# A change to a kernel

A Trainium2 kernel in raw Bass. Each change is traced through the code before it is run; then its result is given, and at the end why.

## The inputs

From the reference program:

~~~python
kernel_name = 'mk_vit_tower_cls_d1_tok_img1024_r4_01a92c'
~~~

The reference program's inputs, by name, type and shape:

~~~text
x: float32 [16, 96, 96, 3]
cls_tok: float32 [1, 1, 256]
L0_tok_W_proj: float32 [256, 768]
L0_tok_b_proj: float32 [256]
L0_tok_pos_emb: float32 [36, 256]
L0_attn_Wq: float32 [256, 256]
L0_attn_Wk: float32 [256, 256]
L0_attn_Wv: float32 [256, 256]
L0_attn_Wo: float32 [256, 256]
L0_attn_bo: float32 [256]
L0_attn_betas: float32 [1, 4, 1, 1]
L0_attn_mem: float32 [4, 64, 64]
L0_attn_z: float32 [4, 64, 1]
L0_ffn_ln_gamma: float32 [256]
L0_ffn_ln_beta: float32 [256]
L0_ffn_router_w: float32 [8, 256]
L0_ffn_w12: float32 [8, 2048, 256]
L0_ffn_w3: float32 [8, 256, 1024]
~~~

## The kernel

This version passes the check below. Parts that the changes do not touch are left out, as marked.

~~~python
from contextlib import ExitStack
import numpy as np
import concourse.bass as bass
from concourse import mybir
F32 = mybir.dt.float32
F32R = mybir.dt.float32r
BF16 = mybir.dt.bfloat16
U32 = mybir.dt.uint32
ALU = mybir.AluOpType
ACT = mybir.ActivationFunctionType
AX_X = mybir.AxisListType.X
P = 128
D = 256
KD = D // P
IMAGES, SIDE, PATCH, CHANNELS = 16, 96, 16, 3
NPATCH = (SIDE // PATCH) ** 2
S = NPATCH + 1
T = IMAGES * S
KE = PATCH * PATCH * CHANNELS // P
IMG_PER_GROUP = P // S
G_ROWS = IMG_PER_GROUP * S
GROUPS = -(-T // G_ROWS)
ROWS = [min(G_ROWS, T - g * G_ROWS) for g in range(GROUPS)]
HEADS, HD = 4, 64
HALF = T // 2
EXPERTS, TOPK = 8, 2
F = 1024
FC = F // P
CAP = -(-T * TOPK * 5 // (4 * EXPERTS))
CW = 192
TAIL = CW - P
PAIRS = EXPERTS // 2
EPS = 1e-5
W12_PARTS = 4
W12_PART = KD * 2 * F // W12_PARTS
FAR = 4096.0
MASKED = -3.0e38
def vit_tower(nc, xT, wpT, pos_cls, bias_rows, wqkvoT, bo, betas, mem_diag, z4, gamma, beta, routerT, w12T, w3T,
              c_mask, c_before, c_ident, c_slots, c_token, c_dup, c_head, out):
    with ExitStack() as ctx:
        def sb(name, shape, dt=F32):
            return ctx.enter_context(nc.sbuf_tensor(name, shape, dt))
# ... lines 43 to 54 stand in the diff
        top = sb("top", [G_ROWS, GROUPS, 8])
        top_i = sb("top_i", [G_ROWS, GROUPS, 8], U32)
        top_f = sb("top_f", [G_ROWS, GROUPS, 8])
        hot0 = sb("hot0", [G_ROWS, GROUPS, EXPERTS])
        hot1 = sb("hot1", [G_ROWS, GROUPS, EXPERTS])
        hot = sb("hot", [G_ROWS, GROUPS, EXPERTS])
        place = sb("place", [G_ROWS, EXPERTS, GROUPS])
        gap = sb("gap", [G_ROWS, GROUPS])
        e1 = sb("e1", [G_ROWS, GROUPS])
        p0 = sb("p0", [G_ROWS, GROUPS])
        p1 = sb("p1", [G_ROWS, GROUPS])
        wt = sb("wt", [G_ROWS, EXPERTS, GROUPS])
        wt1 = sb("wt1", [G_ROWS, EXPERTS, GROUPS])
        info = sb("info", [G_ROWS, EXPERTS, GROUPS, 4], F32R)
        w12 = [sb(f"w12_{b}", [P, KD * 2 * F]) for b in range(2)]
        w3 = [sb(f"w3_{b}", [P, FC * D]) for b in range(2)]
        def split_buffers(b):
            return [sb(f"{n}_{b}", [P, size], F32R) for n, size in
                    (("w12_hi", KD * 2 * F), ("w12_lo", KD * 2 * F), ("w3_hi", FC * D), ("w3_lo", FC * D))]
        w_split = [split_buffers(0)]
# ... lines 75 to 80 stand in the diff
        mask_bf = sb1("mask_bf", [G_ROWS, G_ROWS], BF16)
        mask = sb1("mask", [G_ROWS, G_ROWS])
        before = sb1("before", [G_ROWS, G_ROWS])
        ones = sb1("ones", [G_ROWS, G_ROWS])
        x_flat = sb1("x_flat", [P, GROUPS * KE * G_ROWS])
# ... lines 86 to 91 left out
        wp_sb = sb1("wp_sb", [P, KE, D])
        w_sb = sb1("w_sb", [P, 4, KD, D])
        bo_b = sb1("bo_b", [G_ROWS, D])
        gamma_b = sb1("gamma_b", [G_ROWS, D])
        beta_b = sb1("beta_b", [G_ROWS, D])
        router_sb = sb1("router_sb", [P, KD, EXPERTS])
# ... lines 98 to 103 left out
        h = sb1("h", [G_ROWS, GROUPS, D])
        hn = sb1("hn", [G_ROWS, GROUPS, D])
        hnT = sb1("hnT", [P, KD, T])
        v_sb = sb1("v_sb", [G_ROWS, GROUPS, D])
        qT = sb1("qT", [P, 2, T])
        kT = sb1("kT", [P, 2, T])
        qneg = sb1("qneg", [P, 2, T])
        sqT = sb1("sqT", [P, 2, T])
# ... lines 112 to 114 left out
        denT = sb1("denT", [2 * HEADS, T], F32R)
# ... lines 116 to 123 left out
        xnT = sb1("xnT", [P, 2, KD, G_ROWS])
# ... lines 125 to 129 left out
        rstd1 = sb1("rstd1", [G_ROWS, GROUPS])
        rstd2 = sb1("rstd2", [G_ROWS, GROUPS])
        minus_half = sb1("minus_half", [G_ROWS, 1])
        dense.close()
# ... lines 134 to 148 stand in the diff
        in_pos = sem("in_pos")
        pos_done = sem("pos_done")
        in_attn = sem("in_attn")
        in_ffn = sem("in_ffn")
# ... lines 153 to 189 left out
        h2_stored = sem("h2_stored")
# ... lines 191 to 208 left out
        pick_done = sem("pick_done")
        gather_done = sem("gather_done")
        xb_done = sem("xb_done")
        slots_in_psum = sem("slots_in_psum")
# ... lines 213 to 218 stand in the diff
        w3_hi_done = sem("w3_hi_done")
# ... lines 220 to 226 stand in the diff
        scattered = [sem(f"scattered{n}") for n in range(4)]
        def cols(g):
            return slice(g * G_ROWS, g * G_ROWS + ROWS[g])
        WIDE = [(m, n) for m in range(2) for n in range(2)]
        def half(n):
            return slice(n * HALF, (n + 1) * HALF)
        S_BANK = ((0, 1), (2, 3))
        PT_BANK = 4
        PV_BANK, WO_BANK = 5, 6
        ROUTER_BANK = 7
        PLACE_BANK = 3
        block = ctx.enter_context(nc.Block())
# ... lines 239 to 245 stand in the diff
            sp.sem_inc(hid_lo_done, 4)
            for g in range(GROUPS):
                sp.dma_start(x_sb[:, g, :, :], xT[g]).then_inc(in_x[g], 16)
                if g == 0:
                    sp.dma_start(pos[:, :], pos_cls).then_inc(in_pos, 16)
                    sp.dma_start(bias[:, :], bias_rows).then_inc(in_pos, 16)
            sp.dma_start(mask[:, :], c_mask).then_inc(in_attn, 16)
            sp.dma_start(bo_b[:, :], bo.partition_broadcast(G_ROWS)).then_inc(in_attn, 16)
            sp.dma_start(gate[:, :], betas.partition_broadcast(G_ROWS)).then_inc(in_attn, 16)
            sp.dma_start(z_sb[:, :, :], z4).then_inc(in_attn, 16)
            sp.dma_start(mem_bd[:, :, :], mem_diag).then_inc(in_attn, 16)
            sp.dma_start(head_rows[:, :, :], c_head).then_inc(in_attn, 16)
            for b in range(2):
                sp.dma_start(w12[b][:, :], w12T[b]).then_inc(w12_in[b], 16)
                sp.dma_start(w3[b][:, :], w3T[b]).then_inc(w3_in[b], 16)
                if b == 0:
                    sp.dma_start(gamma_b[:, :], gamma.partition_broadcast(G_ROWS)).then_inc(in_ffn, 16)
                    sp.dma_start(beta_b[:, :], beta.partition_broadcast(G_ROWS)).then_inc(in_ffn, 16)
                    sp.dma_start(router_sb[:, :, :], routerT).then_inc(in_ffn, 16)
                    sp.dma_start(before[:, :], c_before).then_inc(in_ffn, 16)
                    sp.dma_start(slot_iota[:, :], c_slots.partition_broadcast(G_ROWS)).then_inc(in_ffn, 16)
                    sp.dma_start(expert_iota[:, :], c_slots[0:EXPERTS].partition_broadcast(G_ROWS)).then_inc(in_ffn, 16)
                    sp.dma_start(token_plus1[:, :], c_token).then_inc(in_ffn, 16)
                    sp.dma_start(dup_far[:, :], c_dup).then_inc(in_ffn, 16)
            for g in range(GROUPS):
                sp.wait_ge(h2_done, g + 1)
                sp.dma_start(out[g * G_ROWS:g * G_ROWS + ROWS[g], :], h2[0:ROWS[g], g, :]).then_inc(h2_stored, 16)
            with sp.Fori(1, PAIRS) as i:
                for b in range(2):
                    sp.wait_ge(w12_lo_done[0], 4 * i + 2 * (b + 1) - 4)
                    sp.wait_ge(w12_lo_done[1], 4 * i + 2 * (b + 1) - 4)
                    sp.dma_start(w12[b][:, :], w12T[bass.ds(2 * i + b, 1)].rearrange("o p n -> (o p) n")).then_inc(w12_in[b], 16)
                    sp.wait_ge(w3_lo_done, 2 * i + b + 1 - 2)
                    sp.dma_start(w3[b][:, :], w3T[bass.ds(2 * i + b, 1)].rearrange("o p n -> (o p) n")).then_inc(w3_in[b], 16)
            for n in range(4):
                sp.wait_ge(scattered[n], 16 * PAIRS)
            sp.wait_ge(h2_stored, 16 * GROUPS)
        @block.tensor
        def _(pe):
            E_BANK, T_BANK, V_BANK = (0, 1), (2, 3), (4, 5)
            def embed(g):
# ... lines 287 to 291 left out
                o = bank[E_BANK[g % 2]][0:R, 0:D]
                pe.wait_ge(in_x[g], 16)
                for k in range(KE):
                    mm = pe.matmul(o, x_sb[:, g, k, 0:R], wp_sb[:, k, :], start=(k == 0), stop=(k == KE - 1))
                mm.then_inc(embed_done, 1)
            def turn_hn(g):
# ... lines 298 to 303 left out
                for k in range(KD):
                    tr = pe.transpose(bank[T_BANK[g % 2]][:, k * P:k * P + R], hn[0:R, g, k * P:(k + 1) * P], ident[0:R, 0:R])
                tr.then_inc(hnT_in_psum, 1)
            def value(g):
# ... lines 308 to 313 left out
                for k in range(KD):
                    mm = pe.matmul(bank[V_BANK[g % 2]][0:R, 0:D], hnT[:, k, cols(g)], w_sb[:, 2, k, :],
                                   start=(k == 0), stop=(k == KD - 1))
                mm.then_inc(v_in_psum, 1)
# ... lines 318 to 324 left out
            QK_BANK = (0, 1, 6, 7)
            pe.wait_ge(h_copied, GROUPS)
            for which in range(2):
                for n, (m, hf) in enumerate(WIDE):
                    if which == 1:
                        pe.wait_ge(q_done, n + 1)
                    for k in range(KD):
                        mm = pe.matmul(bank[QK_BANK[n]][:, 0:HALF], w_sb[:, which, k, m * P:(m + 1) * P],
                                       hnT[:, k, half(hf)], start=(k == 0), stop=(k == KD - 1))
                    mm.then_inc(qk_in_psum, 1)
            def memory_den():
                pe.wait_ge(v_done, GROUPS)
                for g in range(GROUPS):
                    R = ROWS[g]
                    for m in range(2):
                        if g == 0 or cols(g - 1).stop <= HALF < cols(g).stop:
                            pe.wait_ge(sq_done, (1 if g == 0 else 2) + 2 * m)
                        mm = pe.matmul(bank[4][0:R, g * HEADS:(g + 1) * HEADS], sqT[:, m, cols(g)], z_sb[:, m, :],
                                       start=(m == 0), stop=(m == 1))
                mm.then_inc(den_in_psum, 1)
# ... lines 345 to 362 left out
            def score(g):
# ... lines 364 to 369 left out
                for hd in range(HEADS):
                    rows = slice(HD * (hd % 2), HD * (hd % 2) + HD)
                    mm = pe.matmul(bank[S_BANK[g % 2][hd % 2]][0:R, (hd // 2) * R:(hd // 2 + 1) * R], qT[rows, hd // 2, cols(g)],
                                   kT[rows, hd // 2, cols(g)], start=False, stop=True, skip_group_check=True)
                mm.then_inc(s_in_psum, 1)
# ... lines 375 to 384 left out
            def attend(g):
# ... lines 386 to 389 left out
                for hd in range(HEADS):
                    rows = slice(HD * (hd % 2), HD * (hd % 2) + HD)
                    mm = pe.matmul(bank[PV_BANK][rows, (hd // 2) * R:(hd // 2 + 1) * R],
                                   v_sb[0:R, g, hd * HD:(hd + 1) * HD], probsT[0:R, g % 2, hd, 0:R], start=True, stop=True)
                mm.then_inc(pv_done, 1)
            def project(g):
# ... lines 396 to 399 left out
                for k in range(2):
                    mm = pe.matmul(bank[WO_BANK][0:R, 0:D], aoT[:, g % 2, k, 0:R], w_sb[:, 3, k, :],
                                   start=(k == 0), stop=(k == 1))
                mm.then_inc(wo_done, 1)
            def turn_xn(g):
# ... lines 405 to 408 left out
                for k in range(KD):
                    tr = pe.transpose(bank[ROUTER_BANK][:, k * P:k * P + R], xn[0:R, g, k * P:(k + 1) * P], ident[0:R, 0:R])
                tr.then_inc(xnT_in_psum, 1)
            def route(g):
                R = ROWS[g]
                pe.wait_ge(xnT_done, g + 1)
                for k in range(KD):
                    mm = pe.matmul(bank[ROUTER_BANK][0:R, 2 * P:2 * P + EXPERTS], xnT[:, g % 2, k, 0:R],
                                   router_sb[:, k, :], start=(k == 0), stop=(k == KD - 1))
                mm.then_inc(logits_in_psum, 1)
# ... lines 419 to 430 left out
            for g in range(GROUPS - 1):
                later = GROUPS - 1 - g
                pe.matmul(bank[PLACE_BANK][0:G_ROWS, (g + 1) * EXPERTS:GROUPS * EXPERTS].rearrange("p (g e) -> p g e", e=EXPERTS),
                          ones[:, :], hot[:, g:g + 1, :].broadcast_to([G_ROWS, later, EXPERTS]),
                          start=(g == 0), stop=False, skip_group_check=True)
            pe.wait_ge(hot_done, 2)
            mm = pe.matmul(bank[PLACE_BANK][0:G_ROWS, 0:GROUPS * EXPERTS], before[:, :],
                           hot[:, :, :].rearrange("p g e -> p (g e)"), start=False, stop=True, skip_group_check=True)
            mm.then_inc(count_done, 1)
            def gather(i, b):
                pe.wait_ge(pick_done, 2 * (2 * i + b) + 1)
                for k in range(KD):
                    for part, x in enumerate((xn_hi, xn_lo)):
                        for g in range(GROUPS):
                            if k == 0 and part == 0 and g == GROUPS // 2:
                                pe.wait_ge(pick_done, 2 * (2 * i + b) + 2)
                            R = ROWS[g]
                            mm = pe.matmul(bank[4 + k][:, part * CW:(part + 1) * CW], x[0:R, g, k * P:(k + 1) * P],
                                           pick[0:R, g, :], start=(g == 0), stop=(g == GROUPS - 1))
                    mm.then_inc(gather_done, 1)
            def slot_info(i, b):
                for s in range(2):
                    o = bank[5][:, 2 * CW + 4 * s:2 * CW + 4 * s + 4]
                    for g in range(GROUPS):
                        R = ROWS[g]
                        mm = pe.matmul(o, pick[0:R, g, s * TAIL:s * TAIL + P],
# ... lines 457 to 509 stand in the diff
            act.dma_start(ident[:, :], c_ident).then_inc(in_ident, 16)
            act.dma_start(w_sb[:, :, :, :], wqkvoT).then_inc(in_attn, 16)
            def copy_hnT(g):
                R = ROWS[g]
                act.wait_ge(hnT_in_psum, g + 1)
                act.activation(hnT[:, :, cols(g)], bank[2 + g % 2][:, 0:2 * P].rearrange("p (k c) -> p k c", k=KD)[:, :, 0:R],
                               ACT.Copy).then_inc(hnT_done, 1)
            def copy_v(g):
                R = ROWS[g]
                act.wait_ge(v_in_psum, g + 1)
                act.activation(v_sb[0:R, g, :], bank[4 + g % 2][0:R, 0:D], ACT.Copy).then_inc(v_done, 1)
# ... lines 521 to 526 left out
            act.activation(gate[:, :], gate[:, :], ACT.Exp, scale=-1.0).then_inc(gate_exp, 1)
            QK_BANK = (0, 1, 6, 7)
            for n, (m, hf) in enumerate(WIDE):
                act.wait_ge(qk_in_psum, n + 1)
                act.activation(qT[:, m, half(hf)], bank[QK_BANK[n]][:, 0:HALF], ACT.Copy).then_inc(q_done, 1)
                act.wait_ge(qneg_done, n + 1)
                act.activation(qneg[:, m, half(hf)], qneg[:, m, half(hf)], ACT.Exp).then_inc(qexp_done, 1)
            for n, (m, hf) in enumerate(WIDE):
                act.wait_ge(qk_in_psum, 4 + n + 1)
                act.activation(kT[:, m, half(hf)], bank[QK_BANK[n]][:, 0:HALF], ACT.Copy).then_inc(k_done, 1)
            def split_w12(i, b, parts):
                for n in parts:
                    if n == 0:
                        act.wait_ge(w12_in[b], 16 * i + 16)
                    piece = slice(n * W12_PART, (n + 1) * W12_PART)
                    act.activation(w_split[b][0][:, piece], w12[b][:, piece], ACT.Copy).then_inc(w12_hi_done, 1)
# ... lines 543 to 551 left out
            def copy_probsT(g):
# ... lines 553 to 556 left out
                act.activation(probsT[0:R, g % 2, :, 0:R], bank[PT_BANK][0:R, 0:HEADS * R].rearrange("p (h c) -> p h c", h=HEADS),
                               ACT.Copy).then_inc(pT_done, 1)
            def split_xn(g):
                R = ROWS[g]
                act.wait_ge(xn_done, g + 1)
                act.activation(xn_hi[0:R, g, :], xn[0:R, g, :], ACT.Copy).then_inc(xn_hi_done, 1)
            def copy_xnT(g):
# ... lines 564 to 567 left out
                act.activation(xnT[:, g % 2, :, 0:R], bank[ROUTER_BANK][:, 0:2 * P].rearrange("p (k c) -> p k c", k=KD)[:, :, 0:R],
                               ACT.Copy).then_inc(xnT_done, 1)
            split_w12(0, 0, (0, 1))
            softmax(0)
            act.wait_ge(denT_in_psum, 1)
            first = GROUPS // 2 * G_ROWS
            act.activation(denT[:, 0:first], bank[4][0:2 * HEADS, 0:first], ACT.Copy).then_inc(denT_done, 1)
            act.activation(denT[:, first:T], bank[5][0:2 * HEADS, 0:T - first], ACT.Copy).then_inc(denT_done, 1)
            for n in range(len(WIDE)):
# ... lines 577 to 579 left out
                act.activation(memgate[:, n % 2, :], bank[4 + n % 2][:, 0:HALF], ACT.Copy).then_inc(memgate_done, 1)
            for t in range(GROUPS + 7):
# ... lines 582 to 584 left out
                if t in (2, 3):
                    split_w12(0, 0, (t,))
            act.wait_ge(gap_done, 1)
            act.activation(e1[:, :], gap[:, :], ACT.Exp).then_inc(e1_done, 1)
            def take_tokens(i, b):
                for k in range(KD):
# ... lines 591 to 621 stand in the diff
            def then(ins):
                steps[0] += 1
                ins.then_inc(dve_step, 1)
                dve.wait_ge(dve_step, steps[0])
            dve.memset(minus_half[:, :], -0.5).then_inc(consts_set, 1)
            dve.memset(ones[:, :], 1.0)
            dve.wait_ge(in_ident, 16)
            dve.tensor_copy(ident_bf[:, :], ident[0:G_ROWS, 0:G_ROWS])
# ... lines 630 to 635 left out
            def norm1(g):
                R = ROWS[g]
                dve.wait_ge(rstd1_done, g + 1)
                dve.tensor_scalar(hn[0:R, g, :], h[0:R, g, :], mv1[0:R, g, 0:1], rstd1[0:R, g:g + 1],
                                  ALU.subtract, ALU.mult).then_inc(hn_done, 1)
            for g in range(GROUPS):
# ... lines 642 to 645 left out
                dve.tensor_tensor(h[0:R, g, :], bank[g % 2][0:R, 0:D], pos[0:R, :], ALU.add).then_inc(h_copied, 1)
# ... lines 647 to 649 left out
                dve.tensor_scalar(var1[0:R, g:g + 1], mv1[0:R, g, 1:2], EPS, None, ALU.add).then_inc(var1_done, 1)
# ... lines 651 to 655 left out
            then(dve.tensor_scalar(gate[:, :], gate[:, :], 1.0, None, ALU.add))
            then(dve.reciprocal(gate[:, :], gate[:, :]))
            then(dve.tensor_scalar(keep[:, :], gate[:, :], -1.0, 1.0, ALU.mult, ALU.add))
            for n, (m, hf) in enumerate(WIDE):
                dve.wait_ge(q_done, n + 1)
                dve.tensor_scalar(qneg[:, m, half(hf)], qT[:, m, half(hf)], 0.0, None, ALU.min).then_inc(qneg_done, 1)
            for n, (m, hf) in enumerate(WIDE):
                dve.wait_ge(qexp_done, n + 1)
                dve.scalar_tensor_tensor(out=sqT[:, m, half(hf)], in0=qT[:, m, half(hf)], scalar=0.0,
                                         in1=qneg[:, m, half(hf)], op0=ALU.max, op1=ALU.add).then_inc(sq_done, 1)
            def row_max(g):
# ... lines 667 to 672 left out
                dve.tensor_scalar(negmax[0:R, g, :], negmax[0:R, g, :], -1.0, None, ALU.mult).then_inc(max_done, 1)
            def memory_den():
# ... lines 675 to 677 left out
                dve.tensor_scalar(den2[:, 0:full], bank[4][0:G_ROWS, 0:full], 1e-6, None, ALU.add)
                then(dve.tensor_scalar(den2[0:ROWS[-1], full:full + HEADS], bank[4][0:ROWS[-1], full:full + HEADS], 1e-6, None, ALU.add))
# ... lines 680 to 682 left out
                dve.tensor_tensor(den_split[:, :, 1, :], den[:, :, :], den_split[:, :, 0, :].bitcast(F32),
                                  ALU.subtract).then_inc(den_done, 1)
            def memory_part(n, m, hf):
                dve.wait_ge(memgate_done, n + 1)
                dve.tensor_tensor(memT[:, m, half(hf)], bank[6 + n % 2][:, 0:HALF], memgate[:, n % 2, :], ALU.mult).then_inc(mem_done, 1)
            def normalise(g):
# ... lines 689 to 691 left out
                then(dve.tensor_tensor(psums[0:R, g, :], psums[0:R, g, :], keep[0:R, :], ALU.mult))
                dve.tensor_tensor(probs[0:R, g % 2, :, 0:R], probs[0:R, g % 2, :, 0:R],
                                  psums[0:R, g, :].unsqueeze(2).broadcast_to([R, HEADS, R]), ALU.mult).then_inc(pn_done, 1)
            def add_memory(g):
# ... lines 696 to 701 left out
                dve.tensor_tensor(aoT[:, g % 2, :, 0:R], bank[PV_BANK][:, 0:2 * R].rearrange("p (m c) -> p m c", m=2),
                                  memT[:, :, cols(g)], ALU.add).then_inc(ao_done, 1)
            def residual(g):
# ... lines 705 to 707 left out
                dve.tensor_tensor(h2[0:R, g, :], bank[WO_BANK][0:R, 0:D], h[0:R, g, :], ALU.add).then_inc(h2_done, 1)
                dve.wait_ge(h2_done, g + 1)
                then(dve.bn_stats(stats[0:R, g, :], h2[0:R, g, :]))
                then(dve.bn_aggr(mv2[0:R, g, :], stats[0:R, g, :]))
                dve.tensor_scalar(var2[0:R, g:g + 1], mv2[0:R, g, 1:2], 1.0 + EPS, EPS * EPS, ALU.mult, ALU.add).then_inc(var2_done, 1)
            def norm2(g):
# ... lines 714 to 716 left out
                then(dve.scalar_tensor_tensor(out=xg[0:R, g, :], in0=h2[0:R, g, :], scalar=mv2[0:R, g, 0:1],
                                              in1=gamma_b[0:R, :], op0=ALU.subtract, op1=ALU.mult))
                dve.wait_ge(rstd2_done, g + 1)
                dve.scalar_tensor_tensor(out=xn[0:R, g, :], in0=xg[0:R, g, :], scalar=rstd2[0:R, g:g + 1],
                                         in1=beta_b[0:R, :], op0=ALU.mult, op1=ALU.add).then_inc(xn_done, 1)
            def rank(g):
                R = ROWS[g]
                dve.wait_ge(logits_in_psum, g + 1)
                dve.tensor_scalar(logits[0:R, g, :], bank[ROUTER_BANK][0:R, 2 * P:2 * P + EXPERTS], 1e4, -1e4,
# ... lines 726 to 729 left out
            def choices(g0, g1):
                R, gs = ROWS[g0], slice(g0, g1)
                then(dve.tensor_copy(top_f[:, gs, :], top_i[:, gs, :]))
                hots = expert_iota[:, :].unsqueeze(1).broadcast_to([G_ROWS, g1 - g0, EXPERTS])
                dve.tensor_tensor(hot0[:, gs, :], hots, top_f[:, gs, 0:1].broadcast_to([G_ROWS, g1 - g0, EXPERTS]), ALU.is_equal)
                then(dve.tensor_tensor(hot1[:, gs, :], hots, top_f[:, gs, 1:2].broadcast_to([G_ROWS, g1 - g0, EXPERTS]), ALU.is_equal))
                dve.tensor_tensor(hot[0:R, gs, :], hot0[0:R, gs, :], hot1[0:R, gs, :], ALU.add).then_inc(hot_done, 1)
            def split_w12(i, b):
                for n in range(W12_PARTS // 2, W12_PARTS):
                    dve.wait_ge(w12_hi_done, W12_PARTS * (2 * i + b) + n + 1)
                    piece = slice(n * W12_PART, (n + 1) * W12_PART)
                    yield dve.tensor_tensor(w_split[b][1][:, piece], w12[b][:, piece], w_split[b][0][:, piece].bitcast(F32),
                                            ALU.subtract).then_inc(w12_lo_done[0], 1)
# ... lines 743 to 750 stand in the diff
                                      ALU.is_equal).then_inc(pick_done, 1)
# ... lines 752 to 758 stand in the diff
            for t in range(GROUPS + 7):
                for lag, stage in ((5, residual), (4, add_memory), (1, row_max), (6, rank), (5, norm2), (2, normalise)):
                    if 0 <= t - lag < GROUPS and not (stage == row_max and t - lag < 2):
                        stage(t - lag)
# ... lines 763 to 769 left out
            then(dve.scalar_tensor_tensor(out=place_gp, in0=bank[PLACE_BANK][0:G_ROWS, 0:GROUPS * EXPERTS].rearrange("p (g e) -> p g e", e=EXPERTS),
                                          scalar=1.0, in1=hot[:, :, :], op0=ALU.add, op1=ALU.mult))
            dve.tensor_scalar(place[:, :, :], place[:, :, :], -1.0, None, ALU.add).then_inc(place_done, 1)
            dve.wait_ge(place_done, 1)
            dve.wait_ge(xn_lo_done, GROUPS)
            choose(0, 0)
            dve.tensor_tensor(gap[:, :], top[:, :, 1], top[:, :, 0], ALU.subtract).then_inc(gap_done, 1)
            dve.wait_ge(e1_done, 1)
            then(dve.tensor_scalar(p0[:, :], e1[:, :], 1.0, 1e-12, ALU.add, ALU.add))
            then(dve.reciprocal(p0[:, :], p0[:, :]))
            then(dve.tensor_tensor(p1[:, :], p0[:, :], e1[:, :], ALU.mult))
            wt_gp = wt[:, :, :].rearrange("p e g -> p g e")
            wt1_gp = wt1[:, :, :].rearrange("p e g -> p g e")
            dve.tensor_tensor(wt_gp, hot0[:, :, :], p0[:, :].unsqueeze(2).broadcast_to([G_ROWS, GROUPS, EXPERTS]), ALU.mult)
            then(dve.tensor_tensor(wt1_gp, hot1[:, :, :], p1[:, :].unsqueeze(2).broadcast_to([G_ROWS, GROUPS, EXPERTS]), ALU.mult))
            then(dve.tensor_tensor(wt[:, :, :], wt[:, :, :], wt1[:, :, :], ALU.add))
            dve.tensor_copy(info[:, :, :, 0], token_plus1[:, :].unsqueeze(1).broadcast_to([G_ROWS, EXPERTS, GROUPS]))
            then(dve.tensor_copy(info[:, :, :, 1], wt[:, :, :]))
            dve.tensor_tensor(info[:, :, :, 2], wt[:, :, :], info[:, :, :, 1].bitcast(F32), ALU.subtract).then_inc(info_done, 1)
            def slots(i, b):
                step = 4 * (2 * i + b)
                dve.wait_ge(slots_in_psum, 2 * i + b + 1)
# ... lines 792 to 801 stand in the diff
                dve.wait_ge(slots_stage, step + 3)
# ... lines 803 to 835 stand in the diff
            pool.tensor_tensor(pos[:, :], pos[:, :], bias[:, :], ALU.add).then_inc(pos_done, 1)
            pool.wait_ge(consts_set, 1)
            for g in range(GROUPS):
                R = ROWS[g]
                pool.wait_ge(var1_done, g + 1)
                pool.tensor_tensor(rstd1[0:R, g:g + 1], var1[0:R, g:g + 1], minus_half[0:R, :], ALU.pow).then_inc(rstd1_done, 1)
            pool.wait_ge(in_attn, 112)
            for g in range(GROUPS):
# ... lines 844 to 863 stand in the diff
                    pool.wait_ge(var2_done, t + 1)
                    pool.tensor_tensor(rstd2[0:R, t:t + 1], var2[0:R, t:t + 1], minus_half[0:R, :], ALU.pow).then_inc(rstd2_done, 1)
                if t >= 1:
                    split_xn(t - 1)
            def scatter(e, s):
# ... lines 869 to 884 stand in the diff
    mask = np.where(seen, 0, MASKED).astype(np.float32)
    before = (q[:, None] < q[None, :]).astype(np.float32)
    slots = np.arange(CW, dtype=np.float32)
    slots[CAP:] = -2 - np.arange(CW - CAP)
    token = np.minimum(q[:, None] + G_ROWS * np.arange(GROUPS)[None, :] + 1, T).astype(np.float32)
    dup = np.zeros((P, 2), np.float32)
    dup[:P - TAIL, 1] = FAR
# ... lines 892 to 894 left out
    return [mask, before, np.eye(P, dtype=np.float32), slots, token, dup, head.reshape(2 * HEADS, 2, P)]
def kernel(x, cls_tok, L0_tok_W_proj, L0_tok_b_proj, L0_tok_pos_emb, L0_attn_Wq, L0_attn_Wk, L0_attn_Wv, L0_attn_Wo,
# ... lines 897 to 904 left out
    tokens = np.pad(patches, ((0, 0), (1, 0), (0, 0))).reshape(T, -1)
    tokens = np.pad(tokens, ((0, GROUPS * G_ROWS - T), (0, 0))).reshape(GROUPS, G_ROWS, KE, P)
# ... lines 907 to 912 left out
    for n in range(HEADS):
        rows = slice(n % 2 * HD, (n % 2 + 1) * HD)
        mem_diag[rows, n // 2, rows] = mem[n]
        z4[rows, n // 2, n] = z[n, :, 0]
    weights = [np.asarray(w).T for w in (L0_attn_Wq, L0_attn_Wk, L0_attn_Wv, L0_attn_Wo)]
    arrays = [
        tokens.transpose(0, 3, 2, 1),
        to_partitions(np.asarray(L0_tok_W_proj).T, KE),
        np.tile(image_rows, (IMG_PER_GROUP, 1)),
        np.tile(bias_rows, (IMG_PER_GROUP, 1)),
        np.stack([to_partitions(w, KD) for w in weights], axis=1),
        np.asarray(L0_attn_bo), np.asarray(L0_attn_betas).reshape(HEADS), mem_diag, z4,
        np.asarray(L0_ffn_ln_gamma), np.asarray(L0_ffn_ln_beta),
        to_partitions(np.asarray(L0_ffn_router_w).T, KD),
        np.asarray(L0_ffn_w12).transpose(0, 2, 1).reshape(EXPERTS, KD, P, 2 * F).transpose(0, 2, 1, 3).reshape(EXPERTS, P, -1),
        np.asarray(L0_ffn_w3).transpose(0, 2, 1).reshape(EXPERTS, FC, P, D).transpose(0, 2, 1, 3).reshape(EXPERTS, P, -1),
# ... lines 929 to 931 left out
    for n, a in enumerate(arrays):
# ... lines 933 to 935 left out
    args.append(nc.dram_tensor("out", (T, D), F32, kind="ExternalOutput").ap())
    vit_tower(nc, *args)
    r = run_bass_kernel_spmd(nc, [inputs], core_ids=[0])
    return r.results[0]["out"].reshape(IMAGES, S, D)
~~~

## The check

Each version is built for the chip and then run in the instruction-level simulator with its race detector on. The run must end, and the outputs must be finite and agree with the reference within bounds. A version can fail by a data race, a semaphore race, a deadlock, NaN or inf, wrong values, a read of memory that it has not written, or a refusal by the build. The simulator fills memory that was never written with NaN and refuses most reads of bytes that still belong to an earlier tile.

## Change 1, to the kernel above

~~~diff
--- before.py
+++ after.py
@@ -43,12 +43,11 @@
         def sem(name):
             return ctx.enter_context(nc.semaphore(name))
         bank = [ctx.enter_context(nc.psum_tensor(f"bank{i}", [P, 512], F32)) for i in range(8)]
-        ident = sb("ident", [P, P])
         slot_iota = sb("slot_iota", [G_ROWS, CW])
         expert_iota = sb("expert_iota", [G_ROWS, EXPERTS])
         token_plus1 = sb("token_plus1", [G_ROWS, GROUPS])
         dup_far = sb("dup_far", [P, 2])
-        h2 = sb("h2", [G_ROWS, GROUPS, D])
+        h2 = sb("h2", [P, GROUPS, D])
         xn_hi = sb("xn_hi", [G_ROWS, GROUPS, D], F32R)
         xn_lo = sb("xn_lo", [G_ROWS, GROUPS, D], F32R)
         logits = sb("logits", [G_ROWS, GROUPS, EXPERTS])
@@ -75,6 +74,7 @@
         dense = ExitStack()
         def sb1(name, shape, dt=F32):
             return dense.enter_context(nc.sbuf_tensor(name, shape, dt))
+        ident = sb1("ident", [P, P])
         pos = sb1("pos", [G_ROWS, D])
         bias = sb1("bias", [G_ROWS, D])
         ident_bf = sb1("ident_bf", [G_ROWS, G_ROWS], BF16)
@@ -134,15 +134,18 @@
         w_split.append(split_buffers(1))
         pick = sb("pick", [G_ROWS, GROUPS, CW], F32R)
         xb = sb("xb", [P, KD, 2, CW], F32R)
-        sg = sb("sg", [P, 4, CW])
+        hi_lo = sb("hi_lo", [P, 2, CW])
+        gate_sum = sb("gate_sum", [P, 2, CW])
+        up_sum = sb("up_sum", [P, 4, CW])
+        sg = sb("sg", [P, 2, CW])
         hid = sb("hid", [P, 4, CW])
-        hid_hi = sb("hid_hi", [P, FC, CW], F32R)
-        hid_lo = sb("hid_lo", [P, FC, CW], F32R)
+        hid_hi = [sb(f"hid_hi{b}", [P, FC, CW], F32R) for b in range(2)]
+        hid_lo = [sb(f"hid_lo{b}", [P, FC, CW], F32R) for b in range(2)]
         slot_row = sb("slot_row", [P, 2])
         slot_far = sb("slot_far", [P, 2])
-        w_slot = sb("w_slot", [P, 2])
+        w_slot = [sb(f"w_slot{b}", [P, 2]) for b in range(2)]
         slot_token = [sb(f"slot_token{b}", [P, 2], U32) for b in range(2)]
-        yw = [sb(f"yw_{n}", [P, D]) for n in range(4)]
+        yw = [h2[:, n, :] for n in range(4)]
         in_embed = sem("in_embed")
         in_x = [sem(f"in_x{g}") for g in range(GROUPS)]
         in_ident = sem("in_ident")
@@ -213,6 +216,7 @@
         slots_stage = sem("slots_stage")
         slots_done = sem("slots_done")
         gu_done = sem("gu_done")
+        hi_lo_out = sem("hi_lo_out")
         silu_done = sem("silu_done")
         w12_hi_done = sem("w12_hi_done")
         w12_lo_done = [sem(f"w12_lo_done_{who}") for who in ("dve", "pool")]
@@ -220,7 +224,8 @@
         w3_lo_done = sem("w3_lo_done")
         hid_hi_done = sem("hid_hi_done")
         hid_lo_done = sem("hid_lo_done")
-        h_bank = [sem(f"h_bank{n}") for n in range(4)]
+        hid_done = sem("hid_done")
+        summed = [sem(f"summed{n}") for n in range(4)]
         y_done = sem("y_done")
         yw_done = [sem(f"yw_done{s}") for s in range(2)]
         yw_free = [sem(f"yw_free{n}") for n in range(4)]
@@ -239,7 +244,7 @@
         @block.sync
         def _(sp):
             for n in range(4):
-                sp.sem_inc(h_bank[n], 1)
+                sp.sem_inc(summed[n], 1)
                 sp.sem_inc(yw_free[n], 1)
             for s in range(2):
                 sp.sem_inc(yw_done[s], 1)
@@ -457,53 +462,64 @@
                                        info[0:R, bass.ds(2 * i + b, 1), g, :].rearrange("p o c -> p (o c)"),
                                        start=(g == 0), stop=(g == GROUPS - 1))
                 mm.then_inc(slots_in_psum, 1)
-            def gate_up(i, b):
-                hi, lo = (w.rearrange("p (k f) -> p k f", k=KD) for w in (w_split[b][0][:, :], w_split[b][1][:, :]))
+            def weights_ready(i, b):
                 pe.wait_ge(w12_hi_done, W12_PARTS * (2 * i + b + 1))
                 for n in range(2):
                     pe.wait_ge(w12_lo_done[n], W12_PARTS // 2 * (2 * i + b + 1))
-                for fc in range(FC):
-                    pe.wait_ge(h_bank[fc % 4], 2 * (2 * i + b) + fc // 4 + 1)
-                    for part, off in ((0, 0), (1, F)):
-                        o = bank[fc % 4][:, part * CW:part * CW + CW]
-                        ws = slice(off + fc * P, off + (fc + 1) * P)
-                        for k in range(KD):
-                            pe.matmul(o, hi[:, k, ws], xb[:, k, 0, :], start=(k == 0), stop=False)
-                            pe.matmul(o, hi[:, k, ws], xb[:, k, 1, :], start=False, stop=False)
-                            mm = pe.matmul(o, lo[:, k, ws], xb[:, k, 0, :], start=False, stop=(k == KD - 1))
+            def gate_up(i, b, fc):
+                hi, lo = (w.rearrange("p (k f) -> p k f", k=KD) for w in (w_split[b][0][:, :], w_split[b][1][:, :]))
+                for part in range(2):
+                    n = 2 * (fc % 2) + part
+                    pe.wait_ge(summed[n], 4 * (2 * i + b) + fc // 2 + 1)
+                    ws = slice(part * F + fc * P, part * F + (fc + 1) * P)
+                    both, o = bank[n][:, 0:2 * CW], bank[n][:, 0:CW]
+                    for k in range(KD):
+                        tokens = xb[:, k, :, :].rearrange("p s c -> p (s c)")
+                        if k < KD - 1:
+                            pe.matmul(both, hi[:, k, ws], tokens, start=(k == 0), stop=False, skip_group_check=True)
+                            pe.matmul(o, lo[:, k, ws], xb[:, k, 0, :], start=False, stop=False, skip_group_check=True)
+                        else:
+                            pe.matmul(o, lo[:, k, ws], xb[:, k, 0, :], start=False, stop=False, skip_group_check=True)
+                            mm = pe.matmul(both, hi[:, k, ws], tokens, start=False, stop=True, skip_group_check=True)
                     mm.then_inc(gu_done, 1)
-            def down(i, b):
+            def down(e, b, fc):
                 hi, lo = (w.rearrange("p (f d) -> p f d", f=FC) for w in (w_split[b][2][:, :], w_split[b][3][:, :]))
-                pe.wait_ge(w3_hi_done, 2 * i + b + 1)
-                pe.wait_ge(w3_lo_done, 2 * i + b + 1)
+                if fc == 0:
+                    pe.wait_ge(w3_hi_done, e + 1)
+                    pe.wait_ge(w3_lo_done, e + 1)
+                    for s in range(2):
+                        pe.wait_ge(yw_done[s], e + 1)
+                pe.wait_ge(hid_hi_done, FC * e + fc + 1)
+                pe.wait_ge(hid_lo_done, 4 + FC * e + fc + 1)
                 for s in range(2):
-                    pe.wait_ge(yw_done[s], 2 * i + b + 1)
                     o = bank[6 + s][:, 0:D]
                     slots = slice(s * TAIL, s * TAIL + P)
-                    for fc in range(FC):
-                        if s == 0:
-                            pe.wait_ge(hid_hi_done, FC * (2 * i + b) + fc + 1)
-                            pe.wait_ge(hid_lo_done, 4 + FC * (2 * i + b) + fc + 1)
-                        pe.matmul(o, hid_hi[:, fc, slots], hi[:, fc, :], start=(fc == 0), stop=False)
-                        pe.matmul(o, hid_hi[:, fc, slots], lo[:, fc, :], start=False, stop=False)
-                        mm = pe.matmul(o, hid_lo[:, fc, slots], hi[:, fc, :], start=False, stop=(fc == FC - 1))
-                    mm.then_inc(y_done, 1)
-            def expert(i, b, last):
+                    pe.matmul(o, hid_hi[b][:, fc, slots], hi[:, fc, :], start=(fc == 0), stop=False)
+                    pe.matmul(o, hid_hi[b][:, fc, slots], lo[:, fc, :], start=False, stop=False)
+                    mm = pe.matmul(o, hid_lo[b][:, fc, slots], hi[:, fc, :], start=False, stop=(fc == FC - 1))
+                    if fc == FC - 1:
+                        mm.then_inc(y_done, 1)
+            def expert(i, b, first=False, last=False):
                 pe.wait_ge(xb_done, 2 * (2 * i + b) + 2)
                 slot_info(i, b)
-                gate_up(i, b)
+                weights_ready(i, b)
+                for fc in range(FC):
+                    gate_up(i, b, fc)
+                    if not first:
+                        down(2 * i + b - 1, 1 - b, fc)
                 if not last:
                     gather(i + b, 1 - b)
-                down(i, b)
             pe.wait_ge(xn_hi_done, GROUPS)
             pe.wait_ge(xn_lo_done, GROUPS)
             gather(0, 0)
             pe.wait_ge(info_done, 1)
+            expert(0, 0, first=True)
             with pe.Fori(0, PAIRS - 1) as i:
-                expert(i, 0, False)
-                expert(i, 1, False)
-            expert(PAIRS - 1, 0, False)
-            expert(PAIRS - 1, 1, True)
+                expert(i, 1)
+                expert(i + 1, 0)
+            expert(PAIRS - 1, 1, last=True)
+            for fc in range(FC):
+                down(EXPERTS - 1, 1, fc)
         @block.scalar
         def _(act):
             act.dma_start(wp_sb[:, :, :], wpT).then_inc(in_embed, 16)
@@ -591,31 +607,43 @@
                     act.wait_ge(gather_done, 2 * (2 * i + b) + k + 1)
                     act.activation(xb[:, k, :, :], bank[4 + k][:, 0:2 * CW].rearrange("p (b c) -> p b c", b=2),
                                    ACT.Copy).then_inc(xb_done, 1)
-            def expert(i, b, last):
-                for fc in range(FC + 1):
-                    if fc < FC:
-                        act.wait_ge(gu_done, FC * (2 * i + b) + fc + 1)
-                        act.activation(sg[:, fc % 4, :], bank[fc % 4][:, 0:CW], ACT.Silu).then_inc(silu_done, 1)
-                    if fc >= 1:
-                        n = fc - 1
-                        act.wait_ge(h_bank[n % 4], 2 * (2 * i + b) + n // 4 + 2)
-                        act.activation(hid_hi[:, n, :], hid[:, n % 4, :], ACT.Copy).then_inc(hid_hi_done, 1)
-                    if fc % 2 == 0 and fc < FC and not last:
-                        split_w12(i + b, 1 - b, (fc // 2,))
-                if not last:
-                    take_tokens(i + b, 1 - b)
+            def outputs(i, b):
                 act.wait_ge(slots_done, 2 * i + b + 1)
                 for s in range(2):
                     act.wait_ge(y_done, 2 * (2 * i + b) + s + 1)
                     act.wait_ge(yw_free[2 * b + s], i + 1)
-                    act.activation(yw[2 * b + s][:, :], bank[6 + s][:, 0:D], ACT.Copy,
-                                   scale=w_slot[:, s:s + 1]).then_inc(yw_done[s], 1)
+                    act.activation(yw[2 * b + s], bank[6 + s][:, 0:D], ACT.Copy,
+                                   scale=w_slot[b][:, s:s + 1]).then_inc(yw_done[s], 1)
+            def expert(i, b, first=False, last=False):
+                for fc in range(FC + 3):
+                    if fc < FC:
+                        for part in range(2):
+                            n = 2 * (fc % 2) + part
+                            act.wait_ge(gu_done, 2 * FC * (2 * i + b) + 2 * fc + part + 1)
+                            act.wait_ge(summed[2 * ((fc - 1) % 2) + part], 4 * (2 * i + b) + (fc - 1) // 2 + 2)
+                            act.activation(hi_lo[:, part, :], bank[n][:, CW:2 * CW], ACT.Copy).then_inc(hi_lo_out, 1)
+                    if fc >= 3:
+                        n = fc - 3
+                        act.wait_ge(hid_done, FC * (2 * i + b) + n + 1)
+                        act.activation(hid_hi[b][:, n, :], hid[:, n % 4, :], ACT.Copy).then_inc(hid_hi_done, 1)
+                    if 1 <= fc <= FC:
+                        n = fc - 1
+                        act.wait_ge(summed[2 * (n % 2)], 4 * (2 * i + b) + n // 2 + 2)
+                        act.activation(sg[:, n % 2, :], gate_sum[:, n % 2, :], ACT.Silu).then_inc(silu_done, 1)
+                    if fc % 2 == 0 and fc < FC and not last:
+                        split_w12(i + b, 1 - b, (fc // 2,))
+                if not first:
+                    outputs(i + b - 1, 1 - b)
+                if not last:
+                    take_tokens(i + b, 1 - b)
+            act.wait_ge(h2_stored, 16 * GROUPS)
             take_tokens(0, 0)
+            expert(0, 0, first=True)
             with act.Fori(0, PAIRS - 1) as i:
-                expert(i, 0, False)
-                expert(i, 1, False)
-            expert(PAIRS - 1, 0, False)
-            expert(PAIRS - 1, 1, True)
+                expert(i, 1)
+                expert(i + 1, 0)
+            expert(PAIRS - 1, 1, last=True)
+            outputs(PAIRS - 1, 1)
         @block.vector
         def _(dve):
             steps = [0]
@@ -743,8 +771,9 @@
             def split_w3(i, b):
                 dve.wait_ge(w3_in[b], 16 * i + 16)
                 dve.tensor_copy(w_split[b][2][:, :], w3[b][:, :]).then_inc(w3_hi_done, 1)
-            def choose(i, b):
-                for gs in (slice(0, GROUPS // 2), slice(GROUPS // 2, GROUPS)):
+            def choose(i, b, halves=(0, 1)):
+                for part in halves:
+                    gs = (slice(0, GROUPS // 2), slice(GROUPS // 2, GROUPS))[part]
                     n = gs.stop - gs.start
                     dve.tensor_tensor(pick[:, gs, :], slot_iota[:, :].unsqueeze(1).broadcast_to([G_ROWS, n, CW]),
                                       place[:, bass.ds(2 * i + b, 1), gs].rearrange("p o g -> p (o g)").unsqueeze(2).broadcast_to([G_ROWS, n, CW]),
@@ -752,7 +781,6 @@
             memory_den()
             row_max(0)
             row_max(1)
-            split_w3(0, 0)
             for n, (m, hf) in enumerate(WIDE):
                 memory_part(n, m, hf)
             first_w12 = split_w12(0, 0)
@@ -792,10 +820,10 @@
                 dve.wait_ge(yw_free[2 * b + 1], i + 1)
                 o = bank[5][:, 2 * CW:2 * CW + 8].rearrange("p (n c) -> p n c", c=4)
                 dve.tensor_copy(slot_row[:, :], o[:, :, 0])
-                dve.tensor_copy(w_slot[:, :], o[:, :, 1]).then_inc(slots_stage, 1)
+                dve.tensor_copy(w_slot[b][:, :], o[:, :, 1]).then_inc(slots_stage, 1)
                 dve.wait_ge(slots_stage, step + 1)
                 dve.tensor_scalar(slot_far[:, :], slot_row[:, :], 0.0, FAR, ALU.is_equal, ALU.mult)
-                dve.tensor_tensor(w_slot[:, :], w_slot[:, :], o[:, :, 2], ALU.add).then_inc(slots_stage, 1)
+                dve.tensor_tensor(w_slot[b][:, :], w_slot[b][:, :], o[:, :, 2], ALU.add).then_inc(slots_stage, 1)
                 dve.wait_ge(slots_stage, step + 2)
                 dve.scalar_tensor_tensor(out=slot_row[:, :], in0=slot_row[:, :], scalar=-1.0, in1=slot_far[:, :],
                                          op0=ALU.add, op1=ALU.add).then_inc(slots_stage, 1)
@@ -803,33 +831,41 @@
                 dve.tensor_tensor(slot_row[:, :], slot_row[:, :], dup_far[:, :], ALU.add).then_inc(slots_stage, 1)
                 dve.wait_ge(slots_stage, step + 4)
                 dve.tensor_copy(slot_token[b][:, :], slot_row[:, :]).then_inc(slots_done, 1)
-            def expert(i, b, last):
+            def expert(i, b, first=False, last=False):
                 pieces = None if last else split_w12(i + b, 1 - b)
-                for fc in range(FC + 2):
+                for fc in range(FC + 4):
+                    if 2 <= fc <= FC + 1:
+                        n = fc - 2
+                        dve.wait_ge(hid_lo_done, FC * (2 * i + b) + n + 1)
+                        dve.wait_ge(silu_done, FC * (2 * i + b) + n + 1)
+                        dve.wait_ge(summed[2 * (n % 2) + 1], 4 * (2 * i + b) + n // 2 + 2)
+                        dve.tensor_tensor(hid[:, n % 4, :], sg[:, n % 2, :], up_sum[:, n % 4, :], ALU.mult).then_inc(hid_done, 1)
+                    if fc >= 4:
+                        n = fc - 4
+                        dve.wait_ge(hid_hi_done, FC * (2 * i + b) + n + 1)
+                        dve.tensor_tensor(hid_lo[b][:, n, :], hid[:, n % 4, :], hid_hi[b][:, n, :].bitcast(F32),
+                                          ALU.subtract).then_inc(hid_lo_done, 1)
                     if fc < FC:
-                        dve.wait_ge(hid_lo_done, FC * (2 * i + b) + fc + 1)
-                        dve.wait_ge(silu_done, FC * (2 * i + b) + fc + 1)
-                        dve.tensor_tensor(hid[:, fc % 4, :], sg[:, fc % 4, :], bank[fc % 4][:, CW:2 * CW],
-                                          ALU.mult).then_inc(h_bank[fc % 4], 1)
-                    if fc >= 2:
-                        n = fc - 2
-                        dve.wait_ge(hid_hi_done, FC * (2 * i + b) + n + 1)
-                        dve.tensor_tensor(hid_lo[:, n, :], hid[:, n % 4, :], hid_hi[:, n, :].bitcast(F32),
-                                          ALU.subtract).then_inc(hid_lo_done, 1)
-                    if fc == 0:
+                        for part, total in enumerate((gate_sum[:, fc % 2, :], up_sum[:, fc % 4, :])):
+                            n = 2 * (fc % 2) + part
+                            dve.wait_ge(hi_lo_out, 2 * FC * (2 * i + b) + 2 * fc + part + 1)
+                            dve.tensor_tensor(total, bank[n][:, 0:CW], hi_lo[:, part, :], ALU.add).then_inc(summed[n], 1)
+                    if fc == 1:
+                        if not first:
+                            dve.wait_ge(yw_done[1], 2 * i + b)
+                        split_w3(i, b)
+                    if fc == 6:
                         slots(i, b)
                     if not last:
-                        if fc == 2:
-                            choose(i + b, 1 - b)
-                        if fc == 3:
-                            split_w3(i + b, 1 - b)
+                        if fc in (2, 3):
+                            choose(i + b, 1 - b, (fc - 2,))
                         if fc in (5, 7):
                             next(pieces)
+            expert(0, 0, first=True)
             with dve.Fori(0, PAIRS - 1) as i:
-                expert(i, 0, False)
-                expert(i, 1, False)
-            expert(PAIRS - 1, 0, False)
-            expert(PAIRS - 1, 1, True)
+                expert(i, 1)
+                expert(i + 1, 0)
+            expert(PAIRS - 1, 1, last=True)
         @block.gpsimd
         def _(pool):
             pool.wait_ge(in_pos, 32)
@@ -844,20 +880,21 @@
                 R = ROWS[g]
                 pool.wait_ge(hn_done, g + 1)
                 pool.tensor_tensor(h[0:R, g, :], h[0:R, g, :], bo_b[0:R, :], ALU.add).then_inc(h_bo_done, 1)
-            def split(i, b):
-                for n in range(W12_PARTS // 2):
-                    pool.wait_ge(w12_hi_done, W12_PARTS * (2 * i + b) + n + 1)
-                    piece = slice(n * W12_PART, (n + 1) * W12_PART)
-                    pool.tensor_tensor(w_split[b][1][:, piece], w12[b][:, piece], w_split[b][0][:, piece].bitcast(F32),
-                                       ALU.subtract).then_inc(w12_lo_done[1], 1)
-                pool.wait_ge(w3_hi_done, 2 * i + b + 1)
-                pool.tensor_tensor(w_split[b][3][:, :], w3[b][:, :], w_split[b][2][:, :].bitcast(F32),
+            def split_w12(e, n):
+                pool.wait_ge(w12_hi_done, W12_PARTS * e + n + 1)
+                piece = slice(n * W12_PART, (n + 1) * W12_PART)
+                pool.tensor_tensor(w_split[e % 2][1][:, piece], w12[e % 2][:, piece], w_split[e % 2][0][:, piece].bitcast(F32),
+                                   ALU.subtract).then_inc(w12_lo_done[1], 1)
+            def split_w3(e):
+                pool.wait_ge(w3_hi_done, e + 1)
+                pool.tensor_tensor(w_split[e % 2][3][:, :], w3[e % 2][:, :], w_split[e % 2][2][:, :].bitcast(F32),
                                    ALU.subtract).then_inc(w3_lo_done, 1)
             def split_xn(g):
                 R = ROWS[g]
                 pool.wait_ge(xn_hi_done, g + 1)
                 pool.tensor_tensor(xn_lo[0:R, g, :], xn[0:R, g, :], xn_hi[0:R, g, :].bitcast(F32), ALU.subtract).then_inc(xn_lo_done, 1)
-            split(0, 0)
+            for n in range(W12_PARTS // 2):
+                split_w12(0, n)
             for t in range(GROUPS + 1):
                 if t < GROUPS:
                     R = ROWS[t]
@@ -869,16 +906,23 @@
                 n = 2 * (e % 2) + s
                 pool.wait_ge(yw_done[s], e + 2)
                 pool.indirect_dma_start(out=out, out_offset=bass.IndirectOffsetOnAxis(ap=slot_token[e % 2][:, s:s + 1], axis=0),
-                                        in_=yw[n][:, :], in_offset=None, bounds_check=T - 1, oob_is_err=False,
+                                        in_=yw[n], in_offset=None, bounds_check=T - 1, oob_is_err=False,
                                         compute_op=ALU.add).then_inc(scattered[n], 16)
+            def scatter_end(e, s):
+                n = 2 * (e % 2) + s
                 pool.wait_ge(scattered[n], 16 * (e // 2) + 16)
                 pool.sem_inc(yw_free[n], 1)
             pool.wait_ge(h2_stored, 16 * GROUPS)
-            for e in range(EXPERTS):
-                if e + 1 < EXPERTS:
-                    split((e + 1) // 2, (e + 1) % 2)
+            for e in range(EXPERTS + 2):
                 for s in range(2):
-                    scatter(e, s)
+                    if e >= 2:
+                        scatter(e - 2, s)
+                    if e + 1 < EXPERTS:
+                        split_w12(e + 1, s)
+                    if e >= 2:
+                        scatter_end(e - 2, s)
+                if e < EXPERTS:
+                    split_w3(e)
 def _constants():
     q = np.arange(G_ROWS)
     seen = (q[:, None] // S == q[None, :] // S) & (q[:, None] >= q[None, :])
~~~

### Trace

1. Hunks in order.
- `ident` moves into the dense stack; `h2` grows to 128 partitions.
- The late buffers gain `hi_lo`, `gate_sum`, `up_sum`, and double `hid_hi`, `hid_lo`, `w_slot`. `sg` shrinks, and `yw` becomes `h2[:, n, :]`.
- Semaphores `hi_lo_out`, `hid_done` and `summed[0..3]` come in; `h_bank` goes. SP seeds `summed` with 1.
- PE: `gate_up` per `fc` uses banks 0-3 with 384 columns; `down(e-1)` is interleaved on banks 6 and 7; `gather` stays after the `fc` loop.
- ACT: `outputs` is delayed by one expert, and `hi_lo` copies are added.
- DVE: sums, `hid` and `hid_lo` at lags 0, 2 and 4; `split_w3` at step 1, `choose` halves at steps 2 and 3, `slots` moved from step 0 to step 6.
- Pool: splits and scatters are reordered, with `scatter_end` separate.

2. Space. S=37, G_ROWS=111, GROUPS=6, CW=192.
- Permanent bytes per partition: 832 for the four constants, 18432 for `h2`, `xn_hi`, `xn_lo`, 1536 for `logits` through `place`, 96, 384, 768, and 98304 for weights: 120352.
- Late buffers: 49152+4608+3072+1536+1536+3072+1536+3072+12288+12288+48 = 92208.
- The sum is 212560 against about 208 KiB = 212992. It fits by a few hundred bytes; rounding each small buffer to 32 bytes adds about 208 and still fits. A coarser rounding cannot be ruled out, so a small build risk remains.
- The dense phase total is unchanged, since `ident` only moves.

3. Does late reuse of `ident` or `h2` collide? `ident` is last read by `turn_xn`, which precedes logits, `hot`, place and the first `pick` write. `yw` overwrites `h2` groups 0-3 after ACT's `act.wait_ge(h2_stored, 16 * GROUPS)`, and norm2's reads precede the whole expert phase. All 128 rows are written by `outputs` before a scatter reads them. Closed.

4. The sums in banks 0-3. With k=0, `start=True` writes 384 columns; the `lo` matmuls add into 0:192; the final `both` adds to both halves. `bank[n][:, 0:CW]` plus the copied 192:384 gives hi·hi + lo·hi + hi·lo, as required. The operand is 384 columns, within one bank.
- `summed[n]`: e=0, fc=0 needs 1 (seed); fc=2 needs 2; e=1, fc=0 needs 5 = 1+4. The last, e=7, fc=7, needs 32 = 1+28+3. Consistent.
- ACT overwrites `hi_lo[:, part, :]` after the previous sum: fc=0 uses index 2+part with 4e+1, fc=1 uses index part with 4e+2. Both are right.
- DVE reads the bank after `hi_lo_out`, so ACT and DVE do not share the bank at once.

5. The `sg`, `gate_sum`, `up_sum`, `hid` rings. At ACT step fc, `hid_hi` n=fc-3 waits `hid_done`, which frees `sg` for n=fc-1. DVE's `hid` at step fc waits `silu_done` for fc-2, which frees `gate_sum[fc%2]`. `up_sum[fc%4]` is freed by the `hid_hi_done` wait for fc-4. `hid` n=4 waits `hid_lo_done` 5 = 4+1, issued at step 4 while `hid` n=4 comes at step 6. Each wait points to an earlier step, so no cycle appears.

6. `down` one expert late. `down(e)` waits `yw_done[s]` e+1, meaning `outputs(e-1)` is finished; ACT issues that at the end of expert e, before it starts expert e+1. `hid_hi[b]` is rewritten in expert e+2, after `outputs(e)` waited on `y_done`. `split_w3(e)` waits `yw_done[1] >= e`, so `down(e-2)` has left `w_split[b][2]`. Pool's low part follows by `w3_hi_done`. Banks 6 and 7 hold separate groups. Closed.

7. Pool. `scatter(e-2,0)` is followed by `scatter_end(e-2,0)` before `scatter(e-2,1)`, so accumulations into `out` remain serial. The loop runs to e=9 and thus scatters expert 7. `w_slot[b]` and `slot_token[b]` are protected by the `yw_free` wait in `slots`. Closed.

8. Is `pick` overwritten while PE still reads it? `choose` at step 2 now precedes `slots`, so the old `slots_in_psum` wait no longer stands before it. But DVE has by then waited `hi_lo_out`, which follows `gu_done` of this expert, and that comes from matmuls issued after `slot_info`. The Trainium skill's TensorE page states that matmuls complete in program order, so the `pick` reads are finished. Closed.

9. What did `slots` before `choose` also protect? `slots` reads `o = bank[5][:, 2 * CW:2 * CW + 8]`. PE's `gather(i + b, 1 - b)` writes `bank[4 + k][:, part * CW:(part + 1) * CW]`, and k=1 is bank 5, on all 128 partitions. Its only waits are `pick_done` 2(e+1)+1 and 2(e+1)+2. Before the change `pick_done` came after `slots`, so the DVE reads of bank 5 came before the gather.

10. Now the pick halves are written at steps 2 and 3, but `slots` runs at step 6. Take e=0: `gather(0, 1)` waits `pick_done` 3 and 4, met at steps 2 and 3. The other thing ahead of it on PE is `gate_up(0, 0, 7)`, which needs `summed[2]` and `summed[3]` at 4: the seed plus fc=1, 3, 5. That is DVE step 5. No wait reaches step 6.

11. For e=1 `down(0, 0, fc)` is added; its waits concern the previous expert's `hid`, `w3` and `yw_done`, all before step 6 of this expert. So bank 5 is written by PE for k=1 with nothing ordering it against the three DVE instructions in `slots` that read `o`. `slots` may also sit waiting on `yw_free`, while PE goes on.

12. Are the columns disjoint? Yes, 0:384 against 384:392, and `start=True` clears bits, not data, so the values survive in memory. The Trainium skill's PSUM page nevertheless counts a TensorE write with a VectorE read in one bank and quadrant as a collision, even at disjoint columns. Timing is near: after the fc=5 sums DVE runs a 1024-element split, `hid`, `hid_lo` and two sums before `slots`, while PE runs `gate_up` 7, `down` 7 and twelve k=0 gather matmuls before bank 5.

13. The next `slot_info(e+1)` into bank 5 is safe: it waits `xb_done`, behind ACT's `hid_done` for n=7 at DVE step 9, after `slots`.

14. Ranking: the unordered bank 5 sharing between `gather` and `slots` is a definite missing order in every non-last expert, met first in expert 0. The tight space total is second. The forecast is a data race as a PSUM bank conflict; the doubt is whether disjoint columns and the actual timing let it through.

Verdict before the run: it fails with a data race (chance of passing: 30 in 100).

### Result

The version failed with a data race.

~~~text
PsumBankConflict: PSUM bank conflict (core 0): DVE READ(bank5) and the earlier PE WRITE(bank5) both use PSUM bank 5, partitions 0-31, and nothing orders them: the earlier instruction is PE instruction #343 and engine DVE is only synchronized with PE instructions through #320.
Prior Instruction I-627 :  PE Matmult out=[dt.float32@bank5_set:[[512, 128], [1, 192]]] in=[dt.float32r@pick_set+384:[[1152, 111], [1, 192]], dt.float32r@xn_hi_set+640:[[1536, 111], [1, 128]]] start_tensor_calc=False stop_tensor_calc=False tile_size=(128, 128) tile_position=(0, 0) 
Current Instruction I-2570 : DVE TensorCopy wait:S[yw_free1]>=1 out=[dt.float32@slot_row_set:[[2, 128], [1, 2]]] in=[dt.float32@bank5_set+384:[[512, 128], [4, 2]]] 
~~~

## Trying a fix

Steps 9 to 11 found this fault. `I-627` is the k=1 `gather` matmul writing `bank5` columns 0:192; `I-2570` is the first copy of `slots`, reading column 384 on, behind `yw_free1`. DVE is synchronized only through PE #320, before #343. PE needs a wait on `slots_done` before the next `gather`.

~~~diff
--- before.py
+++ after.py
@@ -509,4 +509,5 @@
                         down(2 * i + b - 1, 1 - b, fc)
                 if not last:
+                    pe.wait_ge(slots_done, 2 * i + b + 1)
                     gather(i + b, 1 - b)
             pe.wait_ge(xn_hi_done, GROUPS)
~~~

The last instruction of `slots` for expert e raises `slots_done` to e+1, after `slots_stage` has confirmed all reads of bank 5, so the next `gather` starts behind them. The new risk is a cycle. `slots` at step 6 needs this expert's `gate_up` and, through `yw_free`, the scatter of expert e-2; neither needs the held `gather`. No buffer changes size. A later fault hidden by this one remains the main doubt. Chance of passing: 86 in 100.

The patched version passed the check.

The run confirms that the wait removes the conflict and closes no cycle; this version was not run on a chip. The patch cures the fault but adds more order than needed: it also holds the twelve k=0 matmuls, which write only bank 4. It gives up any overlap of that half with `slots`. The wait could stand inside `gather`, before its k=1 matmuls; that form was not run. The rest of the change is kept.

## Why change 1 failed

Two engines that use one bank and quadrant need an order, even at disjoint columns: the rule comes from the Trainium skill's PSUM page, and the check applies it. Before the change `slots` ran ahead of `choose` on DVE, so each `pick_done` that released `gather` came after the reads. On a chip, accesses that overlap raise `PSUM_COLLISION` and can return wrong slot data; nothing prevents the overlap (not run).

The trace in hindsight. The forecast was right. Steps 9 to 11 decided it, and the run bears out step 12's bank rule for disjoint columns.

Step 12 is false for expert 0, where the fault occurs: "`gate_up` 7, `down` 7 and twelve k=0 gather matmuls". `expert(0, 0, first=True)` skips `down`, so 8 + 12 matmuls come before bank 5 is written.

For the check, the result settles the doubt in step 14 over disjoint columns and timing: the message names a missing order. It also settles the space doubt in step 2: the version was built, and its sum of 212560 recounts correctly. The patched version adds no buffer and passes.

To carry over. When a PSUM access moves later past a semaphore increment on the same engine, check whether that increment releases another engine's access to the same bank and quadrant, disjoint columns included.
